# A change to a kernel

A Trainium2 kernel in raw Bass. Each change is traced through the code before it is run; then its result is given, and at the end why.

## The inputs

The reference program's inputs, by name, type and shape:

~~~text
L0_attn_a_x: float32 [2, 2048, 128]
L0_attn_a_W_in: float32 [128, 512]
L0_attn_a_conv_w: float32 [4, 1, 256]
L0_attn_a_conv_b: float32 [256]
L0_attn_a_A_log: float32 [256, 16]
L0_attn_a_D: float32 [256]
L0_attn_a_W_x: float32 [256, 96]
L0_attn_a_W_dt: float32 [64, 256]
L0_attn_a_b_dt: float32 [256]
L0_attn_a_W_out: float32 [256, 128]
L0_attn_b_wq: float32 [64, 128]
L0_attn_b_wk: float32 [64, 128]
L0_attn_b_wv: float32 [64, 128]
L0_attn_b_wo: float32 [128, 64]
L0_ffn_gate_w: float32 [8, 128]
L0_ffn_ln_gamma: float32 [128]
L0_ffn_ln_beta: float32 [128]
L0_ffn_fc1s: float32 [8, 512, 128]
L0_ffn_b1s: float32 [8, 512]
L0_ffn_fc2s: float32 [8, 128, 512]
L0_ffn_b2s: float32 [8, 128]
~~~

## The kernel

This version passes the check below. Parts that the changes do not touch are left out, as marked.

~~~python
from contextlib import ExitStack
import concourse.bass as bass
from concourse import mybir
F32 = mybir.dt.float32
F32R = mybir.dt.float32r
BF16 = mybir.dt.bfloat16
F16 = mybir.dt.float16
I32 = mybir.dt.int32
ACT = mybir.ActivationFunctionType
ALU = mybir.AluOpType
P = 128
BANK = 512
LN_EPS = 1e-5
def layer_norm_constants(dve, chain, at, stats, moments, source, tiles):
    for i in range(tiles):
        dve.bn_stats(stats[:, i, :], source(i)).then_inc(chain, 1)
    dve.wait_ge(chain, at + tiles)
    for i in range(tiles):
        dve.bn_aggr(moments[:, i, :], stats[:, i, :]).then_inc(chain, 1)
    dve.wait_ge(chain, at + 2 * tiles)
    return at + 2 * tiles
def mamba(nc, X, ident, x, W_in, conv_w, conv_b, A_log, D, W_x, W_dt, b_dt, W_out):
    BATCH, L, DM = x.shape
    KC, _, CH = conv_w.shape
    NS = A_log.shape[1]
    R = W_dt.shape[0]
    KB = CH // P
    TILES = L // P
    CHUNK = 1024
    NCHUNK = L // CHUNK
    CT = CHUNK // P
    TB = CHUNK // BANK
    BT = BANK // P
    RING = 4
    CHUNKS = BATCH * NCHUNK
    HALF = NS
    HALVES = CHUNKS * KB
    STEPS = HALVES * NS
    PERIOD = KB * NS
    LEFT = 1
    B_AT, LOW_AT, C_AT = 64, 96, 96
    assert NCHUNK == 2 and BATCH == 2 and R <= B_AT and KB == TB == 2
    with nc.cleanup_on_exit(), ExitStack() as ctx:
        def sb(name, shape, dt=F32):
            return ctx.enter_context(nc.sbuf_tensor(name, shape, dt))
        def sem(name):
            return nc.alloc_semaphore(name)
        psum = ctx.enter_context(nc.psum_tensor("m_psum", [P, 8, BANK], F32))
        Y, DRIVE, PIECE = 0, 2, 6
        w_z = sb("w_z", [P, CH])
        w_tap = sb("w_tap", [P, KC, CH])
        w_x = sb("w_x", [P, KB, R + 2 * NS])
        w_all = sb("w_all", [P, KB, P])
        w_dt = sb("w_dt", [R, CH])
        w_out = sb("w_out", [P, KB, DM])
        chan = sb("chan", [P, 3, KB])
        skip = sb("skip", [P, KB, P])
        decay_rate = sb("decay_rate", [P, KB, NS])
        pick_r = sb("pick_r", [P, NS, P], F32R)
# ... lines 60 to 64 left out
        u = sb("u", [P, NCHUNK, KB, CHUNK])
        z = sb("z", [P, KB, CHUNK])
        dt = sb("dt", [P, KB, CHUNK])
        dtu = sb("dtu", [P, KB, CHUNK])
        b_split = sb("b_split", [P, NCHUNK, CHUNK], F32R)
        low_c = sb("low_c", [P, CHUNK])
        low = low_c[0:R]
        c_rows = low_c[C_AT:C_AT + NS]
        carry = sb("carry", [P, KB, NS])
        decay = sb("decay", [P, RING, CHUNK])
# ... lines 75 to 80 stand in the diff
        w_u = product[:, 0, 0:CH]
        taps = product[:, 1, 0:KC * CH].rearrange("p (j c) -> p j c", j=KC)
        c_dram = nc.dram_tensor("c_dram", [NCHUNK, NS, CHUNK], F32, kind="Internal").ap()
        x_loaded = [sem(f"x_loaded{g}") for g in range(CHUNKS)]
        u_weights = sem("u_weights")
        w_loaded = sem("w_loaded")
        constants = sem("m_constants")
        taps_ready = sem("taps_ready")
# ... lines 89 to 105 left out
        c_stored = sem("c_stored")
        b_high = sem("b_high")
        b_ready = sem("b_ready")
        v_summed = sem("v_summed")
        clamped = sem("clamped")
        dt_exp = sem("dt_exp")
        dt_log = sem("dt_log")
        v_again = sem("v_again")
# ... lines 114 to 119 stand in the diff
        scanned = sem("scanned")
        carried = sem("carried")
        product_ready = sem("product_ready")
        summed = sem("summed")
        y_taken = sem("y_taken")
        y_back = sem("y_back")
        gated = sem("gated")
        projected = sem("projected")
        added = sem("added")
        block = ctx.enter_context(nc.Block())
# ... lines 130 to 142 stand in the diff
                if not last:
                    out.append(("u", g + 1, i % KB, i // KB, u_at[i]))
                out.append(("z", g, i // TB, i % TB, (z_at[i],)))
            out += [("back", g, 0, t, (21,)) for t in range(TB)]
# ... lines 147 to 157 stand in the diff
        FINISH = [("back", CHUNKS - 1, 1, t, ()) for t in range(TB)]
        FINISH += [("out", CHUNKS - 1, 0, t, ()) for t in range(TB)]
        PIECES += FINISH
# ... lines 161 to 167 stand in the diff
            return g % NCHUNK == 0
        def place(n):
            h, s = divmod(n, NS)
            return h // KB, h % KB, s
        def carry_count(n):
            g = n // PERIOD
            return (g // NCHUNK) * PERIOD + n % PERIOD + 1
        def pair(n):
            return psum[:, DRIVE + TB * (n % 2):DRIVE + TB * (n % 2) + TB, :]
        @block.sync
        def _(sp):
            for g in range(CHUNKS):
                b, c = divmod(g, NCHUNK)
                sp.dma_start(X[:, g * CT:(g + 1) * CT, :],
# ... lines 182 to 192 left out
            for n in range(STEPS):
                g, k, s = place(n)
# ... lines 195 to 198 left out
                sp.dma_start(c_all[:, n % RING, :], c_dram[g % 2, s:s + 1, :].broadcast_to([P, CHUNK])
                             ).then_inc(c_loaded[n % RING], 16)
        @block.gpsimd
        def _(pool):
            pool.memset(w_all[:], 0.0).then_inc(constants, 1)
            pool.memset(pick, 0.0).then_inc(constants, 1)
            for n, base in enumerate((-B_AT, -LOW_AT)):
                pool.wait_ge(constants, 2 + n)
                pool.affine_select(out=pick, in_=pick, compare_op=ALU.not_equal, fill=1.0,
                                   base=base, pattern=[[-1, NS], [0, P]],
                                   channel_multiplier=1).then_inc(constants, 1)
            pool.wait_ge(u_weights, 16 * 3)
            for j in range(KC):
                pool.tensor_tensor(w_tap[:, j, :], w_u, taps[:, j, :], ALU.mult).then_inc(taps_ready, 1)
            pool.wait_ge(constants, 4)
            pool.wait_ge(taps_ready, KC)
            pool.tensor_copy(pick_r[B_AT:P], pick[B_AT:P]).then_inc(constants, 1)
            pool.wait_ge(w_loaded, 16 * 7)
            pool.wait_ge(constants, 5)
            for k in range(KB):
                pool.tensor_scalar(skip[:, k, :], ident[:], chan[:, 1, k:k + 1], None,
                                   ALU.mult).then_inc(skip_ready, 1)
            pool.wait_ge(skip_ready, KB)
            def dt_times_u(g, k):
                pool.wait_ge(dt_ready, count_of("again", g, k, TB - 1))
# ... lines 224 to 235 stand in the diff
                    pool.wait_ge(summed, n - RING + 1)
                pool.tensor_tensor(product[:, n % RING, :], state[:, n % RING, :],
                                   c_all[:, n % RING, :], ALU.mult).then_inc(product_ready, 1)
        @block.scalar
        def _(act):
            act.dma_start(w_u, W_in[:, 0:CH]).then_inc(u_weights, 16)
            act.dma_start(w_z[:], W_in[:, CH:2 * CH]).then_inc(u_weights, 16)
            act.dma_start(taps, conv_w.rearrange("j o c -> o j c").broadcast_to([P, KC, CH])
                          ).then_inc(u_weights, 16)
            def std(first, end):
                act.wait_ge(variance, end)
                part = rstd[:, first * CT:end * CT]
                act.activation(part, part, ACT.Sqrt).then_inc(std_done, 1)
            def take_turned(g):
                act.wait_ge(turned, g + 1)
                act.copy(xn_T[:, g * BANK:(g + 1) * BANK], psum[:, g % 4, :]).then_inc(xnT_ready, 1)
            def take(piece, number):
                kind, g, k, t, _ = piece
                bank = psum[:, PIECE + number % 2, :]
                span = slice(t * BANK, (t + 1) * BANK)
                if kind == "u":
                    act.wait_ge(u_summed, count_of(*piece[:4]))
                    act.activation(u[:, g % 2, k, span], bank, ACT.Silu,
                                   bias=chan[:, 0, k:k + 1]).then_inc(u_ready, 1)
                elif kind == "z":
                    if g:
                        act.wait_ge(projected, TB * g)
                    act.wait_ge(z_summed, count_of(*piece[:4]))
                    act.activation(z[:, k, span], bank, ACT.Silu).then_inc(z_ready, 1)
                elif kind == "mixed":
                    if g and t == 0:
                        act.wait_ge(c_stored, 16 * g)
                        act.wait_ge(v_again, KB * TB * g)
                    act.wait_ge(mixed_summed, count_of(*piece[:4]))
                    act.copy(low[:, span], bank[0:R]).then_inc(low_ready, 1)
                    act.copy(b_split[B_AT:B_AT + 32, g % 2, span], bank[B_AT:B_AT + 32]).then_inc(b_high, 1)
                    act.copy(c_rows[:, span], bank[C_AT:C_AT + NS]).then_inc(c_taken, 1)
# ... lines 273 to 278 stand in the diff
                act.wait_ge(dt_exp, KB * g + k + 1)
                act.activation(dt[:, k, :], dt[:, k, :], ACT.Ln, bias=1.0).then_inc(dt_log, 1)
            def take_y(h):
                if h:
                    act.wait_ge(y_back, TB * h)
                act.wait_ge(summed, HALF * (h + 1))
                for t in range(TB):
                    act.copy(y_T[:, BT * t:BT * (t + 1), :].rearrange("p i c -> p (i c)"),
                             psum[:, Y + t, :]).then_inc(y_taken, 1)
# ... lines 288 to 292 left out
            for number, piece in enumerate(START):
# ... lines 294 to 299 left out
            for n in range(STEPS):
                g, k, s = place(n)
                if s == 0:
                    act.wait_ge(dt_ready, count_of("again", g, k, TB - 1))
                before = n - RING
                if before >= 0:
                    act.wait_ge(scanned, before + 1)
                    was, was_k, was_s = place(before)
                    if starts_batch(was):
                        act.copy(carry[:, was_k, was_s:was_s + 1],
                                 state[:, n % RING, CHUNK - 1:CHUNK]).then_inc(carried, 1)
                act.activation(decay[:, n % RING, :], dt[:, k, :], ACT.Exp,
                               scale=decay_rate[:, k, s:s + 1]).then_inc(decay_ready, 1)
                if n >= HALF and s == TAKE_Y:
                    take_y(n // HALF - 1)
                for number, piece in enumerate(PIECES):
                    if piece[4] and piece[4][-1] + ACT_LATER == n:
                        take(piece, number)
                if n % PERIOD == SOFTEN_1:
# ... lines 319 to 324 stand in the diff
            at = 0
            def token_stats(g, at):
                dve.wait_ge(x_loaded[g], 16)
                tiles = slice(g * CT, (g + 1) * CT)
                at = layer_norm_constants(dve, dve_chain, at, stats[:, tiles, :], moments[:, tiles, :],
                                          lambda i: X[:, g * CT + i, :], CT)
                dve.tensor_scalar(rstd[:, tiles], moments[:, tiles, 1], LN_EPS, None,
                                  ALU.add).then_inc(variance, 1)
                return at
            def normalise(first, end, at):
                tiles = slice(first * CT, end * CT)
                dve.wait_ge(std_done, 2 if first else 1)
                dve.reciprocal(rstd[:, tiles], rstd[:, tiles]).then_inc(dve_chain, 1)
                dve.wait_ge(dve_chain, at + 1)
                dve.scalar_tensor_tensor(out=shift[:, tiles], in0=moments[:, tiles, 0], scalar=-1.0,
                                         in1=rstd[:, tiles], op0=ALU.mult,
                                         op1=ALU.mult).then_inc(dve_chain, 1)
                dve.wait_ge(dve_chain, at + 2)
                for i in range(first * CT, end * CT):
                    dve.tensor_scalar(xn[:, i, :], X[:, i, :], rstd[:, i:i + 1], shift[:, i:i + 1],
                                      ALU.mult, ALU.add).then_inc(normed, 1)
                return at + 2
            at = normalise(0, 1, token_stats(0, at))
            for g in range(1, CHUNKS):
                at = token_stats(g, at)
            at = normalise(1, CHUNKS, at)
            dve.wait_ge(w_loaded, 16 * 7)
            dve.wait_ge(constants, 1)
            for k in range(KB):
                for first, of, width in ((0, 0, R), (B_AT, R, NS), (C_AT, R + NS, NS)):
                    last = dve.tensor_copy(w_all[:, k, first:first + width], w_x[:, k, of:of + width])
            last.then_inc(w_all_ready, 1)
            def use(piece, number):
                kind, g, k, t, _ = piece
                bank = psum[:, PIECE + number % 2, :]
                span = slice(t * BANK, (t + 1) * BANK)
                if kind == "mixed":
                    dve.wait_ge(b_high, count_of(*piece[:4]))
                    dve.tensor_tensor(b_split[LOW_AT:LOW_AT + 32, g % 2, span],
                                      bank[B_AT:B_AT + 32],
                                      b_split[B_AT:B_AT + 32, g % 2, span].bitcast(F32),
                                      ALU.subtract).then_inc(b_ready, 1)
                elif kind == "v":
                    dve.wait_ge(v_summed, count_of(*piece[:4]))
                    dve.tensor_scalar(dt[:, k, span], bank, chan[:, 2, k:k + 1], 40.0,
                                      ALU.add, ALU.min).then_inc(clamped, 1)
                elif kind == "again":
                    dve.wait_ge(dt_log, KB * g + k + 1)
                    dve.wait_ge(v_again, count_of(*piece[:4]))
                    dve.scalar_tensor_tensor(out=dt[:, k, span], in0=bank, scalar=chan[:, 2, k:k + 1],
                                             in1=dt[:, k, span], op0=ALU.add,
                                             op1=ALU.max).then_inc(dt_ready, 1)
                elif kind == "back":
                    dve.wait_ge(y_back, count_of(*piece[:4]))
                    dve.wait_ge(z_ready, count_of(*piece[:4]))
                    dve.tensor_tensor(z[:, k, span], bank, z[:, k, span], ALU.mult).then_inc(gated, 1)
                elif kind == "out":
                    dve.wait_ge(projected, count_of(*piece[:4]))
                    first = CT * g + BT * t
                    rows = X[:, first:first + BT, :]
                    dve.tensor_tensor(rows, rows, bank.rearrange("p (t d) -> p t d", d=DM),
                                      ALU.add).then_inc(added, 1)
            for number, piece in enumerate(START):
                if piece[:4] == ("again", 0, 0, 0):
                    dve.wait_ge(rate_exp, 1)
                    dve.tensor_scalar(decay_rate[:], decay_rate[:], -1.0, None,
                                      ALU.mult).then_inc(rate_ready, 1)
                    for g in range(TB + 1, BATCH * L // BANK):
                        dve.wait_ge(turned, g + 1)
                        dve.tensor_copy(xn_T[:, g * BANK:(g + 1) * BANK],
                                        psum[:, g % 4, :]).then_inc(xnT_ready, 1)
                use(piece, number)
            dve.wait_ge(dt_ready, TB)
            dve.wait_ge(u_ready, KB * TB)
# ... lines 399 to 414 stand in the diff
                        dve.wait_ge(carried, carry_count(before))
                if not starts_batch(g) and before >= 0 and not starts_batch(before // PERIOD):
                    dve.wait_ge(carried, carry_count(n - PERIOD))
                dve.tensor_tensor_scan(state[:, n % RING, :], decay[:, n % RING, :],
                                       pair(n).rearrange("p a t -> p (a t)"),
# ... lines 420 to 426 stand in the diff
                scan(n)
            for number, piece in enumerate(PIECES):
                if number >= len(PIECES) - len(FINISH):
                    use(piece, number)
        @block.tensor
        def _(pe):
            def turn(g):
                if g >= 4:
                    pe.wait_ge(xnT_ready, g - 3)
                for i in range(4):
                    pe.wait_ge(normed, 4 * g + i + 1)
                    last = pe.transpose(psum[:, g % 4, i * P:(i + 1) * P], xn[:, 4 * g + i, :], ident[:])
                last.then_inc(turned, 1)
            def wait_free(number):
# ... lines 441 to 443 left out
                kind, count = piece[0], count_of(*piece[:4])
                if kind == "u":
                    pe.wait_ge(u_ready, count)
                elif kind == "z":
                    pe.wait_ge(z_ready, count)
                elif kind == "v":
                    pe.wait_ge(clamped, count)
                elif kind == "again":
                    pe.wait_ge(dt_ready, count)
                elif kind == "back":
# ... lines 454 to 459 stand in the diff
                    pe.wait_ge(b_ready, count)
            def unit(piece, number, i):
                kind, g, k, t, _ = piece
                first_token = g * CHUNK
                out = psum[:, PIECE + number % 2, :]
                if i == 0:
                    wait_free(number)
                if kind == "u":
# ... lines 468 to 470 left out
                    first = first_token + t * BANK + j - LEFT
                    lo = LEFT - j if at_start and j < LEFT else 0
                    hi = BANK - (j - LEFT) if at_end and j > LEFT else BANK
                    ins = pe.matmul(out[:, lo:hi], w_tap[:, j, k * P:(k + 1) * P],
                                    xn_T[:, first + lo:first + hi],
# ... lines 476 to 478 left out
                elif kind == "z":
                    first = first_token + t * BANK
                    pe.matmul(out, w_z[:, k * P:(k + 1) * P], xn_T[:, first:first + BANK],
                              start=True, stop=True).then_inc(z_summed, 1)
                elif kind == "mixed":
                    pe.wait_ge(u_ready, count_of("u", g, i, t))
                    ins = pe.matmul(out, w_all[:, i, :], u[:, g % 2, i, t * BANK:(t + 1) * BANK],
                                    start=(i == 0), stop=(i == KB - 1))
                    if i == KB - 1:
                        ins.then_inc(mixed_summed, 1)
                elif kind in ("v", "again"):
# ... lines 490 to 495 stand in the diff
                        last = pe.transpose(out[:, j * P:(j + 1) * P], y_T[:, BT * t + j, :], ident[:])
                    last.then_inc(y_back, 1)
                elif kind == "out":
                    pe.wait_ge(gated, count_of("back", g, KB - 1, t))
                    for j in range(BT):
                        tile = BT * t + j
                        for c in range(KB):
                            last = pe.matmul(out[:, j * DM:(j + 1) * DM],
                                             z[:, c, tile * P:(tile + 1) * P], w_out[:, c, :],
                                             start=(c == 0), stop=(c == KB - 1))
                    last.then_inc(projected, 1)
            for g in range(TB):
                turn(g)
            pe.wait_ge(taps_ready, KC)
            pe.wait_ge(w_loaded, 16 * 7)
            for number, piece in enumerate(START):
                kind, _, k, t, _ = piece
                if (kind, k, t) == ("u", 0, 1):
                    turn(TB)
                if (kind, t) == ("again", 0):
                    for g in range(TB + 1, BATCH * L // BANK):
                        turn(g)
# ... lines 518 to 522 left out
                for i in range(KC if kind == "u" else KB if kind == "mixed" else 1):
                    unit(piece, number, i)
            def sum_state(n):
                g, k, s = place(n)
                h = n // HALF
                if s == 0:
                    pe.wait_ge(y_taken, TB * h)
                    if h == 0:
                        pe.wait_ge(skip_ready, KB)
                    for i in range(CT):
                        pe.matmul(psum[:, Y + i // BT, i % BT * P:(i % BT + 1) * P],
                                  u[:, g % 2, k, i * P:(i + 1) * P], skip[:, k, :],
                                  start=(i % BT == 0), stop=False, skip_group_check=True)
                pe.wait_ge(product_ready, n + 1)
                for i in range(CT):
                    last = pe.matmul(psum[:, Y + i // BT, i % BT * P:(i % BT + 1) * P],
                                     product[:, n % RING, i * P:(i + 1) * P], ident[:],
                                     start=False, stop=(s == NS - 1 and i % BT == BT - 1),
                                     is_transpose=True, skip_group_check=True)
                last.then_inc(summed, 1)
            pe.wait_ge(xnT_ready, BATCH * L // BANK)
            for n in range(STEPS + LAG):
                g, k, s = place(n)
                if n < STEPS:
                    if n >= 2:
# ... lines 548 to 558 stand in the diff
                    for i, when in enumerate(piece[4]):
                        if when == n:
                            unit(piece, number, i)
            for number, piece in enumerate(PIECES):
                if number >= len(PIECES) - len(FINISH):
                    unit(piece, number, 0)
def identity(nc, ident):
    with nc.semaphore("ident_zero") as zeroed, nc.Block() as block:
        @block.gpsimd
        def _(pool):
            pool.memset(ident[:], 0.0).then_inc(zeroed, 1)
            pool.wait_ge(zeroed, 1)
            pool.affine_select(out=ident[:], in_=ident[:], compare_op=ALU.not_equal, fill=1.0, base=0,
                               pattern=[[-1, P]], channel_multiplier=1).then_inc(zeroed, 1)
            pool.wait_ge(zeroed, 2)
def moe(nc, X, ident, shared, name, dst, first_use, gate_w, ln_gamma, ln_beta, fc1s, b1s, fc2s, b2s):
    E, FF, DM = fc1s.shape
    TILES = X.shape[1]
# ... lines 577 to 581 left out
    SPAN = T // J
    HALVES = SPAN // P
    PAIRS = HALVES * P
    ROW = DM + E
    NB = T // BANK
    STEPS = 13
    WAYS = 4
    LO = 32
    HI = K // LO
# ... lines 591 to 600 left out
    with nc.cleanup_on_exit(), ExitStack() as keep:
# ... lines 602 to 609 left out
        with nc.cleanup_on_exit(), ExitStack() as ctx:
            def sb(what, shape, dt=F32):
                return ctx.enter_context(nc.sbuf_tensor(f"{name}_{what}", shape, dt))
            def sem(what):
                return nc.alloc_semaphore(f"{name}_{what}")
            psum = ctx.enter_context(nc.psum_tensor(f"{name}_psum1", [P, 8, BANK], F32))
            COUNTS, PLACES, LISTS, SCORES, W_TURN, SMALL = 0, 1, 2, 4, 5, 7
# ... lines 617 to 622 left out
            again = sb("again", [P, TILES])
# ... lines 624 to 636 left out
            before = sb("before", [P, P])
            same_b = sb("same_b", [P, P], BF16)
            before_b = sb("before_b", [P, P], BF16)
            steps = sb("steps", [P, (STEPS + 1) * WAYS])
# ... lines 641 to 643 left out
            count = sb("count", [P, WAYS - 1], BF16)
# ... lines 645 to 651 left out
            place = sb("place", [P, SPAN])
# ... lines 653 to 688 left out
            made = sem("made")
# ... lines 690 to 711 left out
            def _(sp):
                if first_use:
# ... lines 714 to 719 left out
                    sp.dma_start(b2_all[:].rearrange("p e d -> p (e d)"),
                                 b2s.rearrange("(o e) d -> o (e d)", o=1).broadcast_to([P, E * DM])
# ... lines 722 to 739 left out
            def _(pool):
                for i in range(STEPS):
                    for way in range(WAYS):
                        pool.memset(steps[:, i * WAYS + way:i * WAYS + way + 1], way * 2.0 ** (-1 - 2 * i))
                pool.memset(steps[:, STEPS * WAYS:], 0.0).then_inc(steps_made, 1)
                pool.memset(same[:], 1.0).then_inc(made, 1)
                view = same[:].rearrange("p (e j) -> p e j", j=J)
                pool.wait_ge(made, 1)
                pool.affine_select(out=view, in_=view, compare_op=ALU.is_ge, fill=0.0, base=0,
                                   pattern=[[-J, E], [0, J]], channel_multiplier=1).then_inc(made, 1)
                pool.wait_ge(made, 2)
                pool.affine_select(out=view, in_=view, compare_op=ALU.is_ge, fill=0.0, base=J - 1,
                                   pattern=[[J, E], [0, J]], channel_multiplier=-1).then_inc(made, 1)
                pool.wait_ge(made, 3)
                pool.affine_select(out=before[:], in_=same[:], compare_op=ALU.is_ge, fill=0.0, base=-1,
                                   pattern=[[1, P]], channel_multiplier=-1).then_inc(made, 1)
                pool.memset(ones[:], 1.0).then_inc(made, 1)
                pool.iota(token_i[:], pattern=[[P, HALVES], [0, E], [SPAN, J]], base=-MIDDLE,
                          channel_multiplier=1).then_inc(made, 1)
                pool.wait_ge(made, 6)
# ... lines 760 to 772 left out
            def _(act):
                def roots(h):
# ... lines 775 to 778 left out
                    act.activation(again[:, part], again[:, part], ACT.Sqrt).then_inc(std2_done, 1)
                def take_turned(g):
                    act.wait_ge(f_turned, g + 1)
                    act.copy(f_T[:, g * BANK:(g + 1) * BANK], psum[:, g % 4, :]).then_inc(fT_ready, 1)
                def tanh(g):
                    act.wait_ge(gated, g + 1)
                    act.activation(score[:, g * BANK:(g + 1) * BANK],
                                   psum[0:E, SCORES + g % SCORE_BANKS, :], ACT.Tanh).then_inc(tanh_done, 1)
                def normalise(first, end):
                    for i in range(first, end):
                        act.activation(f[:, i, :], X[:, i, :], ACT.Identity, bias=shift[:, i:i + 1],
                                       scale=rstd[:, i:i + 1]).then_inc(f_first, 1)
# ... lines 791 to 804 left out
                for i in range(TILES):
                    act.activation(rows[:, i, 0:DM], X[:, i, :], ACT.Identity, bias=shift2[:, i:i + 1],
                                   scale=rstd2[:, i:i + 1]).then_inc(rows_ready, 1)
                    if first_use and i % 2:
# ... lines 809 to 812 left out
                        act.copy(where, psum[:, W_TURN + n % 2, :]).then_inc(w_taken, 1)
            @block.vector
            def _(dve):
                def round_score(g):
                    dve.wait_ge(tanh_done, g + 1)
                    part = score[:, g * BANK:(g + 1) * BANK]
                    dve.tensor_scalar(part, part, 1.0, -1.0, ALU.add, ALU.add).then_inc(score_ready, 1)
                at = 0
                for h in range(2):
                    part = slice(h * HT, (h + 1) * HT)
                    at = layer_norm_constants(dve, chain, at, stats[:, part, :], moments[:, part, :],
# ... lines 824 to 829 left out
                    dve.scalar_tensor_tensor(out=shift[:, part], in0=moments[:, part, 0], scalar=-1.0,
                                             in1=rstd[:, part], op0=ALU.mult,
                                             op1=ALU.mult).then_inc(ln_ready, 1)
                    dve.tensor_tensor(again[:, part], rstd[:, part], rstd[:, part],
                                      ALU.mult).then_inc(chain, 1)
                    dve.wait_ge(chain, at + 1)
                    dve.tensor_tensor(again[:, part], again[:, part], moments[:, part, 1],
                                      ALU.mult).then_inc(chain, 1)
                    dve.wait_ge(chain, at + 2)
                    dve.tensor_scalar(again[:, part], again[:, part], LN_EPS, None,
                                      ALU.add).then_inc(variance2, 1)
                    at = at + 2
# ... lines 842 to 846 left out
                for i in range(HT, TILES):
                    dve.tensor_scalar(f[:, i, :], X[:, i, :], rstd[:, i:i + 1], shift[:, i:i + 1],
                                      ALU.mult, ALU.add).then_inc(f_second, 1)
                dve.wait_ge(std2_done, 2)
                dve.reciprocal(again[:], again[:]).then_inc(chain, 1)
                dve.wait_ge(chain, at + 1)
                dve.tensor_tensor(rstd2[:], rstd[:], again[:], ALU.mult).then_inc(ln2_ready, 1)
                dve.tensor_tensor(shift2[:], shift[:], again[:], ALU.mult).then_inc(ln2_ready, 1)
# ... lines 855 to 857 left out
                dve.tensor_scalar(rows[:, :, DM:ROW],
                                  psum[:, SMALL, 0:TILES * E].rearrange("p (i e) -> p i e", e=E), 1.0, 0.5,
                                  ALU.add, ALU.mult).then_inc(weights_ready, 1)
# ... lines 861 to 863 left out
                def quarter(i):
                    dve.wait_ge(moved, i + 1)
                    for way in range(1, WAYS):
                        last = dve.tensor_scalar(hits[:, way - 1, :], search[:], bounds[:, way:way + 1],
                                                 None, ALU.is_ge, ALU.add,
                                                 accum_out=count[:, way - 1:way])
                    last.then_inc(counted, 1)
# ... lines 871 to 877 left out
                    dve.scalar_tensor_tensor(out=bounds[:], in0=passes[:].broadcast_to([P, WAYS]),
                                             scalar=steps[:, bass.ds(WAYS * i + 1, 1)],
                                             in1=following[:], op0=ALU.mult,
                                             op1=ALU.add).then_inc(moved, 1)
                quarter(0)
                with dve.Fori(0, (STEPS - 1) // 4) as m:
                    for n in range(4):
                        quarter(4 * m + n + 1)
                dve.wait_ge(moved, STEPS + 1)
# ... lines 887 to 891 left out
                for n in range(2):
                    dve.wait_ge(link, n + 1)
                    dve.tensor_tensor_scan(rank[:, n, :], ones[:], above[:, n, :], 0.0, ALU.mult,
# ... lines 895 to 904 left out
                for n in range(2):
                    dve.scalar_tensor_tensor(out=rank[:, n, :], in0=rank[:, n, :],
                                             scalar=offset[:, n:n + 1], in1=above[:, n, :],
                                             op0=ALU.add, op1=ALU.mult).then_inc(link, 1)
                dve.wait_ge(link, 8)
                dve.scalar_tensor_tensor(out=place[:], in0=rank[:, 0, :], scalar=FAR, in1=rank[:, 1, :],
# ... lines 911 to 926 left out
                dve.tensor_tensor(token_high[:], token_high[:],
                                  token[:].unsqueeze(1).broadcast_to([P, HI, PAIRS]), ALU.mult)
                for group in range(GROUPS):
                    for n in range(LO):
                        last = dve.tensor_scalar(pairs_of(one_low, group, n), pairs_of(low, group),
                                                 float(n), None, ALU.is_equal)
                    last.then_inc(one_hot, 1)
# ... lines 934 to 944 left out
            def _(pe):
                def turn_weights(n):
# ... lines 947 to 949 left out
                    for q in range(FB):
                        raw = w2_raw[:, e, q * P:(q + 1) * P] if layer else w1_raw[:, e, q, :]
                        last = pe.transpose(psum[:, W_TURN + n % 2, q * P:(q + 1) * P], raw, ident[:])
                    last.then_inc(w_turned, 1)
                if first_use:
                    pe.wait_ge(loaded, 16 * 5)
                    pe.transpose(psum[:, SMALL, 0:E], gate_raw[:], ident[0:E, 0:E]
                                 ).then_inc(small_turned, 1)
                    pe.transpose(psum[:, SMALL, P:P + E * FB], b1_raw[:],
                                 ident[0:E * FB, 0:E * FB]).then_inc(small_turned, 1)
                for g in range(NB + 1):
                    if g < NB:
                        if g >= 4:
                            pe.wait_ge(fT_ready, g - 3)
                        for i in range(4):
                            tile = 4 * g + i
                            pe.wait_ge(f_first if tile < HT else f_second, tile % HT + 1)
                            last = pe.transpose(psum[:, g % 4, i * P:(i + 1) * P], f[:, 4 * g + i, :],
                                                ident[:])
                        last.then_inc(f_turned, 1)
                    if g:
# ... lines 971 to 975 left out
                        pe.matmul(psum[0:E, SCORES + (g - 1) % SCORE_BANKS, :], gate_T[:],
                                  f_T[:, (g - 1) * BANK:g * BANK], start=True, stop=True).then_inc(gated, 1)
                for i in range(TILES):
                    pe.wait_ge(score_ready, i // 4 + 1)
                    last = pe.transpose(psum[:, SMALL, i * E:(i + 1) * E], score[:, i * P:(i + 1) * P],
                                        ident[0:E, 0:E])
                    last.then_inc(score_turned, 1)
# ... lines 983 to 1002 left out
                for h in range(HALVES):
                    last = pe.transpose(psum[:, PLACES, h * P:(h + 1) * P], place[:, h * P:(h + 1) * P],
                                        ident[:])
                last.then_inc(place_turned, 1)
                for group in range(GROUPS):
                    pe.wait_ge(one_hot, group + 1)
                    for n in range(E // GROUPS):
                        e = group * E // GROUPS + n
                        pairs = [h * P + e * J + j for h in range(HALVES) for j in range(J)]
                        for pair in pairs:
                            last = pe.matmul(psum[0:LO, LISTS + group, n * HI:(n + 1) * HI],
                                             one_low[:, :, pair], token_high[:, :, pair],
                                             start=(pair == pairs[0]), stop=(pair == pairs[-1]))
                    last.then_inc(listed, 1)
        with nc.cleanup_on_exit(), ExitStack() as ctx:
            def sb(what, shape, dt=F32):
                return ctx.enter_context(nc.sbuf_tensor(f"{name}_{what}", shape, dt))
            def sem(what):
                return nc.alloc_semaphore(f"{name}_{what}")
            psum = ctx.enter_context(nc.psum_tensor(f"{name}_psum3", [P, 8, BANK], F32))
            YT, HID, OUT = 0, 2, 6
# ... lines 1024 to 1057 left out
            def _(dve):
                def scale_rows(e, r):
                    dve.wait_ge(y_turned, e + 1)
                    dve.tensor_scalar(y_T[:, r, :], psum[:, YT + r, :], gamma[:, 0:1], gamma[:, 1:2],
                                      ALU.mult, ALU.add).then_inc(y_ready, 1)
                scale_rows(0, 0)
                with dve.Fori(0, E // AHEAD) as m:
                    for n in range(AHEAD):
# ... lines 1066 to 1076 left out
                        for t in range(KT):
                            last = dve.tensor_scalar(o[:, n, t, :], o[:, n, t, :],
                                                     got[:, n, t, bass.ds(DM + AHEAD * m + n, 1)], None,
                                                     ALU.mult)
                        last.then_inc(o_ready, 1)
# ... lines 1082 to 1093 left out
            def _(pe):
                def turn_rows(e):
# ... lines 1096 to 1100 left out
                    for t in range(KT):
                        last = pe.transpose(psum[:, YT + e % 2, t * P:(t + 1) * P],
                                            got[:, slot, t, 0:DM], ident[:])
                    last.then_inc(y_turned, 1)
                def second_layer(e):
# ... lines 1106 to 1109 left out
                    for t in range(KT):
                        for q in range(FB):
                            last = pe.matmul(psum[:, OUT + r, t * DM:(t + 1) * DM],
                                             hidden[:, r, q, t * P:(t + 1) * P], w2_T[:, e, q, :],
                                             start=(q == 0), stop=(q == FB - 1))
                    last.then_inc(o_summed, 1)
# ... lines 1116 to 1129 left out
def attention(nc, X, ident, source, wq, wk, wv, wo):
    HD, DM = wq.shape
    BATCH = 2
    TILES = X.shape[1]
    TB = TILES // BATCH
# ... lines 1135 to 1137 left out
    with nc.cleanup_on_exit(), ExitStack() as ctx:
        def sb(what, shape, dt=F32):
            return ctx.enter_context(nc.sbuf_tensor(f"a_{what}", shape, dt))
        def sem(what):
            return nc.alloc_semaphore(f"a_{what}")
        psum = ctx.enter_context(nc.psum_tensor("a_psum", [P, 8, BANK], F32))
# ... lines 1144 to 1187 left out
        def _(dve):
            def link_copy(b, n):
# ... lines 1190 to 1192 left out
                if n == 2:
                    dve.tensor_scalar(where, psum[0:rows, 6, 0:width], SCALE, None,
                                      ALU.mult).then_inc(linked, 1)
# ... lines 1196 to 1204 left out
            at = 0
            for h in range(2):
# ... lines 1207 to 1209 left out
                at = layer_norm_constants(dve, chain, at, stats[:, part, :], moments[:, part, :],
# ... lines 1211 to 1216 left out
                dve.scalar_tensor_tensor(out=shift[:, part], in0=moments[:, part, 0], scalar=-1.0,
                                         in1=rstd[:, part], op0=ALU.mult,
                                         op1=ALU.mult).then_inc(ln_ready, 1)
            dve.wait_ge(ln_ready, 4)
            for i in range(TB, TILES):
                dve.tensor_scalar(f[:, i, :], X[:, i, :], rstd[:, i:i + 1], shift[:, i:i + 1],
                                  ALU.mult, ALU.add).then_inc(f_second, 1)
# ... lines 1224 to 1239 left out
        def _(act):
# ... lines 1241 to 1244 left out
            def normalise(first, end):
                for i in range(first, end):
                    act.activation(f[:, i, :], X[:, i, :], ACT.Identity, bias=shift[:, i:i + 1],
                                   scale=rstd[:, i:i + 1]).then_inc(f_first, 1)
            def take_turned(g):
                act.wait_ge(turned, g + 1)
                act.copy(f_T[:, g * BANK:(g + 1) * BANK], psum[:, g % 4, :]).then_inc(fT_ready, 1)
# ... lines 1252 to 1262 left out
        def _(pe):
            pe.wait_ge(loaded, 16 * 4)
            for n in range(2):
                pe.transpose(psum[:, 7, n * HD:(n + 1) * HD], kv_w[:, n, :],
                             ident[0:HD, 0:HD]).then_inc(small_turned, 1)
            pe.transpose(psum[0:HD, 7, 2 * HD:2 * HD + DM], o_w[:], ident[:]).then_inc(small_turned, 1)
# ... lines 1269 to 1277 left out
            def output(g):
# ... lines 1279 to 1283 left out
                for i in range(4):
                    tile = 4 * g + i
                    last = pe.matmul(psum[:, g % 4, i * P:(i + 1) * P], f_T[:, tile * P:(tile + 1) * P],
                                     mix[:, tile // TB, :], start=True, stop=True)
                last.then_inc(out_ready, 1)
            for g in range(NB):
                if g >= 4:
                    pe.wait_ge(fT_ready, g - 3)
                for i in range(4):
                    tile = 4 * g + i
                    pe.wait_ge(f_first if tile < TB else f_second, tile % TB + 1)
                    last = pe.transpose(psum[:, g % 4, i * P:(i + 1) * P], f[:, tile, :], ident[:])
                    b, first = divmod(tile, TB)
# ... lines 1297 to 1300 left out
                last.then_inc(turned, 1)
# ... lines 1302 to 1313 left out
def build(nc, inputs, out):
# ... lines 1315 to 1317 left out
    BATCH, L, DM = mixer["x"].shape
    T = BATCH * L
    between = nc.dram_tensor("between", [T, DM], F32, kind="Internal").ap()
    with ExitStack() as ctx:
        X = ctx.enter_context(nc.sbuf_tensor("X", [P, T // P, DM], F32))
        ident = ctx.enter_context(nc.sbuf_tensor("ident", [P, P], F32))
        identity(nc, ident)
        mamba(nc, X, ident, **mixer)
        E, FF, _ = experts["fc1s"].shape
# ... lines 1327 to 1353 left out
~~~

## The check

Each version is built for the chip and then run in the instruction-level simulator with its race detector on. The run must end, and the outputs must be finite and agree with the reference within bounds. A version can fail by a data race, a semaphore race, a deadlock, NaN or inf, wrong values, a read of memory that it has not written, or a refusal by the build. The simulator fills memory that was never written with NaN and refuses most reads of bytes that still belong to an earlier tile. The race detector takes semaphore waits and drains, with what follows from them, as order. Queue order serves between TensorE's matmuls and transposes, except in the row-tile case below; on another engine it does not order a compute instruction's write after an earlier compute instruction's read, whatever the distance. It also counts as data races, when nothing orders them, two engines on one PSUM bank and 32-partition quadrant, reads included; two matmuls from different row tiles of one tiling mode into one bank and quadrant; and two Pool instructions in which different Q7 cores both read or both write the same 16 partitions, the cores being counted from each operand's start partition. A wait on an engine's compute instruction covers its earlier compute instructions. Most reads of SBUF or PSUM bytes last written under another tensor's name are refused, padding included.

## Change 1, to the kernel above

~~~diff
--- before.py
+++ after.py
@@ -75,6 +75,9 @@
         state = sb("state", [P, RING, CHUNK])
         product = sb("product", [P, RING, CHUNK])
         c_all = sb("c_all", [P, RING, CHUNK])
+        dtu_T = sb("dtu_T", [P, KB, CT, P])
+        b_T = sb("b_T", [P, NCHUNK, CT, NS])
+        drive_T = sb("drive_T", [P, 2, CT, P])
         y_T = sb("y_T", [P, CT, P])
         xn = decay[:].rearrange("p r (t d) -> p (r t) d", d=DM)
         pick = state[:, 0:2, :].rearrange("p a (s q) -> p (a s) q", q=P)
@@ -114,6 +117,13 @@
         dt_ready = sem("dt_ready")
         dtu_ready = sem("dtu_ready")
         b_bcast = sem("b_bcast")
+        bT_summed = sem("bT_summed")
+        bT_ready = sem("bT_ready")
+        dtu_turned = sem("dtu_turned")
+        dtuT_ready = sem("dtuT_ready")
+        act_drive = sem("act_drive")
+        pool_drive = sem("pool_drive")
+        drive_turned = sem("drive_turned")
         c_loaded = [sem(f"c_loaded{r}") for r in range(RING)]
         decay_ready = sem("decay_ready")
         drive_ready = sem("drive_ready")
@@ -130,13 +140,22 @@
         LAG = 3
         ACT_LATER, DVE_LATER = 2, 1
         TAKE_Y = LAG + 1
+        BY_ACT, BY_POOL = (6, 10, 14), (4, 8, 12)
+        EARLY = 3
+        def maker(n):
+            s = n % NS
+            return "act" if s in BY_ACT else "pool" if s in BY_POOL else "dve"
+        def made(n, *by):
+            return sum(maker(i) in by for i in range(n))
         def beside(g):
             last = g + 1 == CHUNKS
-            out = [("v", g, 1, t, (3,)) for t in range(TB)]
+            out = [("turn", 0, 0, t, (0,)) for t in range(TB)] if g == 0 else []
+            out += [("v", g, 1, t, (3,)) for t in range(TB)]
             if g:
                 out += [("back", g - 1, 1, t, (4,)) for t in range(TB)]
                 out += [("out", g - 1, 0, t, (5 + t,)) for t in range(TB)]
             out += [("again", g, 1, t, (7,)) for t in range(TB)]
+            out += [("turn", g, 1, t, (9,)) for t in range(TB)]
             u_at = ((8, 8, 9, 9), (10, 11, 11, 12), (13, 14, 14, 15), (16, 17, 17, 18))
             z_at = (10, 13, 16, 19)
             for i in range(KB * TB):
@@ -147,11 +166,14 @@
             if not last:
                 out += [("mixed", g + 1, 0, t, (22 + t,) * KB) for t in range(TB)]
                 out += [("v", g + 1, 0, t, (25,)) for t in range(TB)]
+                out += [("bT", g + 1, 0, 0, (26,))]
                 out += [("again", g + 1, 0, t, (28,)) for t in range(TB)]
+                out += [("turn", g + 1, 0, t, (30,)) for t in range(TB)]
             return [(kind, chunk, k, t, tuple(PERIOD * g + at for at in when))
                     for kind, chunk, k, t, when in out]
         START = [("u", 0, k, t, ()) for t in range(TB) for k in range(KB)]
         START += [("mixed", 0, 0, t, ()) for t in range(TB)]
+        START += [("bT", 0, 0, 0, ())]
         START += [("v", 0, 0, t, ()) for t in range(TB)]
         START += [("again", 0, 0, t, ()) for t in range(TB)]
         PIECES = START + [piece for g in range(CHUNKS) for piece in beside(g)]
@@ -161,7 +183,9 @@
         SOFTEN_0, SOFTEN_1 = 25 + ACT_LATER, 3 + ACT_LATER
         DTU_0, DTU_1 = 28 + DVE_LATER, 7 + DVE_LATER
         def count_of(kind, g, k, t):
-            if kind in ("v", "again", "z", "back"):
+            if kind == "bT":
+                return g + 1
+            if kind in ("v", "again", "z", "back", "turn"):
                 return (g * KB + k) * TB + t + 1
             return (g * TB + t) * KB + k + 1 if kind == "u" else g * TB + t + 1
         def starts_batch(g):
@@ -224,12 +248,24 @@
                 pool.wait_ge(u_ready, KB * TB * (g + 1))
                 pool.tensor_tensor(dtu[:, k, :], dt[:, k, :], u[:, g % 2, k, :],
                                    ALU.mult).then_inc(dtu_ready, 1)
+            def drive_by_pool(n):
+                g, k, s = place(n)
+                turn = made(n, "act", "pool")
+                pool.wait_ge(bT_ready, g + 1)
+                pool.wait_ge(dtuT_ready, count_of("turn", g, k, TB - 1))
+                if turn >= 2:
+                    pool.wait_ge(drive_turned, turn - 1)
+                pool.tensor_tensor(drive_T[:, turn % 2], dtu_T[:, k],
+                                   b_T[:, g % 2, :, s:s + 1].broadcast_to([P, CT, P]),
+                                   ALU.mult).then_inc(pool_drive, 1)
             for n in range(STEPS):
                 g, k, s = place(n)
                 if n % PERIOD == DTU_1:
                     dt_times_u(g, 1)
                 if n % PERIOD == DTU_0 and g + 1 < CHUNKS:
                     dt_times_u(g + 1, 0)
+                if n + EARLY < STEPS and maker(n + EARLY) == "pool":
+                    drive_by_pool(n + EARLY)
                 pool.wait_ge(c_loaded[n % RING], 16 * (n // RING + 1))
                 pool.wait_ge(scanned, n + 1)
                 if n >= RING:
@@ -273,6 +309,27 @@
                     if t == TB - 1:
                         act.wait_ge(c_taken, TB * (g + 1))
                         act.dma_start(c_dram[g % 2], c_rows).then_inc(c_stored, 16)
+                elif kind == "bT":
+                    act.wait_ge(bT_summed, g + 1)
+                    if g >= 2:
+                        act.wait_ge(drive_turned, made(PERIOD * (g - 1), "act", "pool"))
+                    act.copy(b_T[:, g % 2].rearrange("p i s -> p (i s)"), bank[:, 0:CT * NS]).then_inc(bT_ready, 1)
+                elif kind == "turn":
+                    act.wait_ge(dtu_turned, count_of(*piece[:4]))
+                    if g:
+                        act.wait_ge(drive_turned, made(PERIOD * (g - 1) + NS * (k + 1), "act", "pool"))
+                    act.copy(dtu_T[:, k, BT * t:BT * (t + 1), :].rearrange("p i c -> p (i c)"),
+                             bank).then_inc(dtuT_ready, 1)
+            def drive_by_act(n, first, end):
+                g, k, s = place(n)
+                turn = made(n, "act", "pool")
+                act.wait_ge(bT_ready, g + 1)
+                act.wait_ge(dtuT_ready, count_of("turn", g, k, (end - 1) // BT))
+                if first == 0 and turn >= 2:
+                    act.wait_ge(drive_turned, turn - 1)
+                for i in range(first, end):
+                    act.activation(drive_T[:, turn % 2, i], dtu_T[:, k, i], ACT.Copy,
+                                   scale=b_T[:, g % 2, i, s:s + 1]).then_inc(act_drive, 1)
             def soften(g, k):
                 act.wait_ge(clamped, count_of("v", g, k, TB - 1))
                 act.activation(dt[:, k, :], dt[:, k, :], ACT.Exp).then_inc(dt_exp, 1)
@@ -319,6 +376,9 @@
                     soften(g, 1)
                 if n % PERIOD == SOFTEN_0 and g + 1 < CHUNKS:
                     soften(g + 1, 0)
+                for ahead, first in ((EARLY, 0), (EARLY - 1, CT // 2)):
+                    if n + ahead < STEPS and maker(n + ahead) == "act":
+                        drive_by_act(n + ahead, first, first + CT // 2)
             take_y(HALVES - 1)
         @block.vector
         def _(dve):
@@ -399,16 +459,18 @@
             dve.tensor_tensor(dtu[:, 0, :], dt[:, 0, :], u[:, 0, 0, :], ALU.mult).then_inc(dtu_ready, 1)
             def force(n):
                 g, k, s = place(n)
-                dve.wait_ge(b_bcast, n + 1)
-                if s == 0:
-                    dve.wait_ge(dtu_ready, KB * g + k + 1)
+                dve.wait_ge(b_bcast, made(n + 1, "dve"))
+                dve.wait_ge(dtu_ready, KB * g + k + 1)
                 dve.tensor_tensor(pair(n), pair(n), dtu[:, k, :].rearrange("p (a t) -> p a t", t=BANK),
                                   ALU.mult).then_inc(drive_ready, 1)
             def scan(n):
                 g, k, s = place(n)
                 before = n - RING
                 dve.wait_ge(decay_ready, n + 1)
-                dve.wait_ge(drive_ready, n + 1)
+                if maker(n) == "dve":
+                    dve.wait_ge(drive_ready, made(n + 1, "dve"))
+                else:
+                    dve.wait_ge(drive_turned, made(n + 1, "act", "pool"))
                 if before >= 0:
                     dve.wait_ge(product_ready, before + 1)
                     if starts_batch(before // PERIOD):
@@ -420,7 +482,8 @@
                                        0.0 if starts_batch(g) else carry[:, k, s:s + 1],
                                        ALU.mult, ALU.add).then_inc(scanned, 1)
             for n in range(STEPS):
-                force(n)
+                if maker(n) == "dve":
+                    force(n)
                 for number, piece in enumerate(PIECES):
                     if piece[4] and piece[4][-1] + DVE_LATER == n:
                         use(piece, number)
@@ -454,6 +517,10 @@
                     pe.wait_ge(gated, count)
                 elif kind == "out":
                     pe.wait_ge(added, count)
+                elif kind == "bT":
+                    pe.wait_ge(bT_ready, count)
+                elif kind == "turn":
+                    pe.wait_ge(dtuT_ready, count)
                 elif kind == "mixed":
                     pe.wait_ge(low_ready, count)
                     pe.wait_ge(c_taken, count)
@@ -490,6 +557,19 @@
                     pe.wait_ge(low_ready, TB * g + t + 1)
                     pe.matmul(out, w_dt[:, k * P:(k + 1) * P], low[:, t * BANK:(t + 1) * BANK],
                               start=True, stop=True).then_inc(v_summed if kind == "v" else v_again, 1)
+                elif kind == "bT":
+                    pe.wait_ge(b_ready, TB * (g + 1))
+                    for j in range(CT):
+                        last = pe.matmul(out[:, j * NS:(j + 1) * NS],
+                                         b_split[B_AT:P, g % 2, j * P:(j + 1) * P], pick_r[B_AT:P, :, 0],
+                                         start=True, stop=True)
+                    last.then_inc(bT_summed, 1)
+                elif kind == "turn":
+                    pe.wait_ge(dtu_ready, KB * g + k + 1)
+                    for j in range(BT):
+                        at = t * BANK + j * P
+                        last = pe.transpose(out[:, j * P:(j + 1) * P], dtu[:, k, at:at + P], ident[:])
+                    last.then_inc(dtu_turned, 1)
                 elif kind == "back":
                     pe.wait_ge(y_taken, count_of(*piece[:4]))
                     for j in range(BT):
@@ -548,11 +628,21 @@
                         pe.wait_ge(scanned, n - 1)
                     if s == 0 and k == 0:
                         pe.wait_ge(b_ready, TB * (g + 1))
-                    for t in range(TB):
-                        last = pe.matmul(pair(n)[:, t, :], pick_r[B_AT:P, s, :],
-                                         b_split[B_AT:P, g % 2, t * BANK:(t + 1) * BANK],
-                                         start=True, stop=True)
-                    last.then_inc(b_bcast, 1)
+                    if maker(n) == "dve":
+                        for t in range(TB):
+                            last = pe.matmul(pair(n)[:, t, :], pick_r[B_AT:P, s, :],
+                                             b_split[B_AT:P, g % 2, t * BANK:(t + 1) * BANK],
+                                             start=True, stop=True)
+                        last.then_inc(b_bcast, 1)
+                    else:
+                        if maker(n) == "act":
+                            pe.wait_ge(act_drive, CT * made(n + 1, "act"))
+                        else:
+                            pe.wait_ge(pool_drive, made(n + 1, "pool"))
+                        for i in range(CT):
+                            last = pe.transpose(pair(n)[:, i // BT, i % BT * P:(i % BT + 1) * P],
+                                                drive_T[:, made(n, "act", "pool") % 2, i], ident[:])
+                        last.then_inc(drive_turned, 1)
                 if n >= LAG:
                     sum_state(n - LAG)
                 for number, piece in enumerate(PIECES):
~~~

### Trace

1. Hunks in order.
- SBUF: adds `dtu_T` [P,2,8,128], `b_T` [P,2,8,NS] and `drive_T` [P,2,8,128].
- Semaphores: adds `bT_summed`, `bT_ready`, `dtu_turned`, `dtuT_ready`, `act_drive`, `pool_drive`, `drive_turned`.
- Schedule: adds `BY_ACT` (6,10,14), `BY_POOL` (4,8,12), `EARLY` = 3, `maker`, `made`. `beside` gains "turn" at 0 (g = 0 only), 9 and 30, and "bT" at 26. START gains one "bT".
- `count_of`: new kinds "bT" and "turn".
- Pool: `drive_by_pool`, called three steps early.
- Scalar: `take` handles "bT" and "turn"; `drive_by_act` runs in two halves.
- Vector: `force` runs only for its own steps; `scan` waits on `drive_ready` or `drive_turned`.
- TensorE: `wait_free` and `unit` learn both kinds; the broadcast into `pair(n)` becomes eight transposes for the other makers.

2. Sizes. The times 28 and 30 within a period, with KB = 2, fit NS = 16 and PERIOD = 32. CHUNK = 1024 gives CT = 8, BT = 4, TB = 2. The new tensors take 8 KiB + 1 KiB + 8 KiB = 17 KiB per partition. Several allocations are in lines left out, so the total cannot be formed.

3. START now holds u×4, mixed×2, bT, v×2, again×2, which is 11 pieces, numbers 0 to 10. Banks are `PIECE + number % 2`, so the odd length only shifts parity. Does bT get its inputs? It waits `b_ready` ≥ 2, which the Vector engine raises in its mixed pieces. It reads `b_split[64:128]`, fully written by the two 32-row writes, and `pick_r[B_AT:P, :, 0]`, a [64,16] operand. The output is 128 columns of one bank. Pieces v and bT start from different rows, but reuse of the bank goes through `wait_free`, here `pe.wait_ge(bT_ready, count)`, and `bT_ready` follows `bT_summed`. That is semaphore order.

4. First trips. PIECES 11 and 12 are turn(0,0,t) at n = 0. `unit` waits `dtu_ready` ≥ 1, raised by the Vector engine after START. Scalar takes them at n = 2, giving `dtuT_ready` = 2. Pool at n = 1 calls `drive_by_pool(4)`: `turn` = 0, waits `bT_ready` ≥ 1 and `dtuT_ready` ≥ 2. Can Scalar reach n = 2 while Pool is parked? For n < 4 `before` is negative, so it needs nothing from Pool. TensorE's n = 0 needs nothing from Pool's step 1 either. So this releases.

5. Steps 3 to 7 of TensorE. v(0,1,t) at 3 are numbers 13 and 14; number 13 waits on piece 11, turn, `dtuT_ready` ≥ 1, available. At n = 4 `maker` is "pool": `pe.wait_ge(pool_drive, 1)`, met by Pool's n = 1. At n = 6 it waits `act_drive` ≥ 8: Scalar gives four at its n = 3 and four at its n = 4. again(0,1,t) at 7 are numbers 15 and 16 and wait `clamped` for 13 and 14; both were issued at 3.

6. Is the old `dtu` still safe now that TensorE reads it? Pool's rewrite waits `dt_ready` of again(g,k), whose producer waited `v_again`, a TensorE matmul issued after turn(g-1,k). An engine wait covers the earlier ones, so the transposes' reads are covered.

7. Does the order in the list still match the order of issue? `beside(0)` lists turn(0,1,t) at `(9,)` right after again, then the loop whose i = 0 entry is `("u", g + 1, i % KB, i // KB, u_at[i])`, with `u_at[0]` = (8, 8, 9, 9). Numbers: turn = 17 and 18, u(1,0,0) = 19. So piece 19 starts at n = 8 and pieces 17 and 18 start at n = 9. Before the change the times were 7, 7, 8, monotone.

8. TensorE at n = 8. First comes `pair(8)`: maker "pool", `pool_drive` ≥ 2, which Pool issues at its n = 5 after `scanned`, `drive_turned` ≥ 1 and the `c_loaded` waits of earlier steps. Then `sum_state(5)`, which needs `product_ready` ≥ 6; Pool's n = 5 product comes after that drive and needs `scanned` ≥ 6, whose drive inputs were issued by TensorE by n = 5. Both pass. Then the piece loop finds `when == 8` for piece 19, i = 0, and calls `unit`, and `if i == 0: wait_free(number)`.

9. What does `wait_free(19)` wait on? Its first lines are left out, but the rest waits for the consumer of an earlier piece, and two pieces share a bank when their numbers differ by 2. Piece 19 uses bank 6 + 1 = 7, as does 17, turn(0,1,0). The new branch says `elif kind == "turn": pe.wait_ge(dtuT_ready, count)`, count = (0·2 + 1)·2 + 0 + 1 = 3.

10. Who raises `dtuT_ready` to 3? Only Scalar's `take` of piece 17, at its n = 9 + 2 = 11, after `act.wait_ge(dtu_turned, 3)`. `dtu_turned` = 3 comes only from TensorE's own transposes of piece 17, at `when == 9`. TensorE stands in n = 8 and never issues them. The value stays at 2. This cycle does not depend on timing.

11. Could anything reorder it? Both `unit` calls are on one TensorE stream in loop order, and PIECES is `START + [...]` with no printed sort. If the hidden lines did not wait on piece 17, bank 7 would hold an unfinished u group when turn's transposes write it, another failure; but the new "turn" branch in `wait_free` shows that such waits are intended.

12. Remaining places. The late pieces run v 25, bT 26, again 28, turn 30, then the next chunk's v at 35: monotone. Later chunks 1 and 2 repeat the 9-against-8 inversion. `drive_T` slots: the writer of turn m waits `drive_turned` ≥ m − 1, covering the read of m − 2. `pair(n)` waits `scanned` ≥ n − 1, covering n − 2. In the transposes `made(n) % 2` equals the maker's `turn % 2`. `b_T` for g ≥ 2 waits `made(32(g-1))`, covering chunk g − 2. Apart from that inversion, none of these fails.

13. Weighing: the only fault found is certain on every schedule. TensorE at n = 8 waits for `dtuT_ready` ≥ 3, which needs its own instructions of n = 9. The rest stalls behind it: Vector `scan` and Pool starve of drives and nothing ends. The forecast is a deadlock; the reservation is the three unseen lines of `wait_free`.

Verdict before the run: it deadlocks (chance of passing: 4 in 100).

### Result

The version deadlocked.

~~~text
DeadlockException: Deadlock detected!
simulate(): machine quiescent with 37 timeline(s) still parked — deadlock:
  core 0 I-108: parked on SemWait { wait: SyncWait { sync_type: semaphore, id: 152, ant_name: Some("product_ready"), wait_mode: sem_ge_imm, wait_value: Some(10), wait_reg: None }, receive_overhead_ns: 0 }
  core 0 I-1094: parked on SemWait { wait: SyncWait { sync_type: semaphore, id: 139, ant_name: Some("dtu_turned"), wait_mode: sem_ge_imm, wait_value: Some(3), wait_reg: None }, receive_overhead_ns: 8 }
  core 0 I-2108: parked on SemWait { wait: SyncWait { sync_type: semaphore, id: 136, ant_name: Some("b_bcast"), wait_mode: sem_ge_imm, wait_value: Some(7), wait_reg: None }, receive_overhead_ns: 11 }
  core 0 I-3327: parked on SemWait { wait: SyncWait { sync_type: semaphore, id: 140, ant_name: Some("dtuT_ready"), wait_mode: sem_ge_imm, wait_value: Some(3), wait_reg: None }, receive_overhead_ns: 29 }
[cut]
~~~

## Trying a fix

Steps 7 to 10 found it. I-3327, `dtuT_ready` ≥ 3, is TensorE in `wait_free(19)` at n = 8; I-1094, `dtu_turned` ≥ 3, is Scalar taking piece 17. Piece 17 must be issued before 19: time 9 becomes 8. The message is cut.

~~~diff
--- before.py
+++ after.py
@@ -156,5 +156,5 @@
                 out += [("out", g - 1, 0, t, (5 + t,)) for t in range(TB)]
             out += [("again", g, 1, t, (7,)) for t in range(TB)]
-            out += [("turn", g, 1, t, (9,)) for t in range(TB)]
+            out += [("turn", g, 1, t, (8,)) for t in range(TB)]
             u_at = ((8, 8, 9, 9), (10, 11, 11, 12), (13, 14, 14, 15), (16, 17, 17, 18))
             z_at = (10, 13, 16, 19)
~~~

Within n = 8 the list order now issues 17 and 18 before 19. Their `dtu_ready` ≥ 2 comes from Pool's n = 8, after Vector's use of `again`, neither needing TensorE's n = 9. Piece 19 then waits for Scalar's n = 10, which needs `scanned` ≥ 7 and drives already turned. Chunks 1 and 2 follow the same pattern. The remaining risk is a later race or value error that the deadlock hid, or something in the left-out lines; the printed waits look complete. Chance of passing: 86 in 100.

The patched version passed the check.

The pass confirms that issuing both turns at 8, ahead of the u piece listed after them, cures the deadlock; the patched version was not run on a chip. All makers and transposes stay. The patch gives up one step of slack: TensorE's n = 8 now waits for Pool's `dtu` product of n = 8 and for Scalar's n = 10. Starting `u_at[0]` at 9 would also restore the order. Chunk 3, with no u piece, did not need the earlier time.

## Why change 1 failed

The rule comes from the code: TensorE issues pieces by step, while `PIECE + number % 2` and `wait_free(number)` order bank reuse by place in `PIECES`, so issue times must not fall between pieces that share a bank. Before the change they ran 7, 7, 8 there. The first lines of `wait_free` are left out, but the parked wait confirms them. A chip would hang too (not run): these waits could not be met in any timing.

The trace in hindsight. Steps 7 to 10 decided it, and they hold. Step 9 inferred the part of `wait_free` that is left out, and step 11 kept that doubt open; I-3327 closes it. Step 13's claim that the other engines stall behind TensorE fits I-2108: Vector steps 0, 1, 2, 3, 5, 7, 9 make `b_bcast` 7. Step 12 also names the inversion in chunks 1 and 2; the patched version removes it there as well, since `beside` gives every chunk the same turn time. Its checks on `drive_T`, `b_T` and `pair(n)` agree with the patched version, which keeps those lines and passes.

To carry over. When a piece is added to a list whose position fixes bank rotation and reuse waits while a separate time fixes issue, check that issue times never fall along the list between pieces that share a bank; a piece issued before its bank predecessor on the same queue waits for work behind itself.
